# A change to a kernel

A Trainium2 kernel in raw Bass. Each change is traced through the code before it is run; then its result is given, and at the end why.

## The inputs

From the reference program:

~~~python
kernel_name = 'mk_seq_preln_d2_jaxref_r4_7e42b8'
~~~

The reference program's inputs, by name, type and shape:

~~~text
L0_attn_x: float32 [8, 1024, 256]
L0_attn_w_qkv: float32 [256, 768]
L0_attn_w_out: float32 [256, 256]
L0_ffn_proj: float32 [256, 16]
L0_ffn_C1: float32 [16, 128]
L0_ffn_Win1: float32 [257, 128]
L0_ffn_Wout1: float32 [1024, 128]
L0_ffn_C2: float32 [16, 128]
L0_ffn_Win2: float32 [1025, 128]
L0_ffn_Wout2: float32 [256, 128]
L1_attn_Wq_down: float32 [256, 1024]
L1_attn_Wk_down: float32 [256, 1024]
L1_attn_Wv_down: float32 [256, 1024]
L1_attn_Wq_up_c: float32 [64, 8]
L1_attn_Wq_up_e: float32 [64, 8]
L1_attn_Wk_up_c: float32 [64, 8]
L1_attn_Wk_up_e: float32 [64, 8]
L1_attn_Wv_up: float32 [64, 16]
L1_attn_Wc: float32 [256, 256]
L1_ffn_Ws1: float32 [256, 128]
L1_ffn_Ws2: float32 [128, 256]
L1_ffn_W1: float32 [8, 256, 128]
L1_ffn_W2: float32 [8, 128, 256]
L1_ffn_Wr: float32 [256, 8]
~~~

## The kernel

This version passes the check below. Parts that the changes do not touch are left out, as marked.

~~~python
import concourse.bass as bass
from concourse import mybir
from concourse.alu_op_type import AluOpType as ALU
from contextlib import ExitStack
F32 = mybir.dt.float32
BF16 = mybir.dt.bfloat16
ACT = mybir.ActivationFunctionType
AX = mybir.AxisListType
P = 128
BANK = 512
LN_EPS = 1e-5
NEG = -1.0e30
LOWEST = -3.0e38
B, T, D = 8, 1024, 256
H = 16
DH = D // H
TT = T // P
KD = D // P
NC = T // BANK
TPC = TT // NC
L = 64
E0, R, O = 16, 128, 1024
OC = O // P
NE, FE = 8, 128
# ... lines 25 to 32 left out
ROWS = ROWS_S + NP
STACK_DMAS = 6
NBUF = 3
# ... lines 36 to 42 stand in the diff
SPREAD = 1.0
WEIGHT_LOADS = 15
FOLD_LOADS = 3 + 2 + 10
SETUP_COPIES = (11, 10)
PACK_S, PACK_T = True, True
BANKS = (0, 1, 2, 3, 4, 6, 7)
SETUP_BANKS = 5
# ... lines 50 to 55 stand in the diff
    return max(P * j, BANK * c), BANK * (c + 1)
def key_tiles(c):
    return range(TPC * (c + 1))
# ... lines 59 to 75 left out
def normalisation(n, b, c):
    return [([("rstd", n, b, c)], "+xn"), ([("norm", n, b, c, 0)], ""), ([("norm", n, b, c, 1)], ""),
            ([("xt", n, b, c, 0)], ""), ([("xt", n, b, c, 1)], "-xn")]
def projection(b, l, c):
    steps = normalisation(2 * l, b, c)
    for m in range(2):
        for w in range(2):
            steps += [([("qk_", b, l, c, m, w)], "" if m or w else "+scratch"), ([("qk", b, l, c, m, w)], "")]
    old = values_before(b, l, c)
    if old:
        steps.append(("after", ("pv", UNIT[old[0], old[1], NG - 1, old[2]], TT - 1)))
    for tp in range(TPC // 2):
        steps += [([("v_", b, l, c, tp)], ""), ([("v", b, l, c, tp)], "")]
    return steps + [("after", ("p2", b, l, c, 1, 0)), ("after", ("p2", b, l, c, 1, 1)), ([], "-scratch")]
def splits(b, l, c, w):
    steps = []
    for m in range(2):
        steps.append(("after", ("qk", b, l, c, m, w)))
        steps += [([(kind, b, l, c, m, w)], "") for kind in (("rot", "add", "p0") if l else ()) + ("rest", "p1", "p2")]
    return steps
def attended(b, l, c):
    steps = [([("yt", b, l, c, 0)], ""), ([("yt", b, l, c, 1)], "")]
    for tp in range(TPC // 2):
        steps += [([("ao_", b, l, c, tp)], ""), ([("ao", b, l, c, tp)], "")]
# ... lines 100 to 109 stand in the diff
    for tp in range(TPC // 2):
        steps.append(([("fo", b, c, tp)], "-scratch" if tp else ""))
# ... lines 112 to 118 stand in the diff
    before = [("after", ("out", n // NC, n % NC))] if n >= 0 else []
    return before + [([("load", b, c)], ""), ([("stat", b, c)], "")]
TIMES = {
    "most": (0.0, ("DVE", 0.19)), "mx": (0.0, ("POOL", 1.15)),
    "load": (0.0, ("SP", 6.0)), "stat": (0.0, ("DVE", 2.2)), "rstd": (0.0, ("POOL", 1.35)), "norm": (0.0, ("ACT", 0.8)),
    "xt": (0.44, ("ACT", 0.6)), "yt": (0.44, ("ACT", 0.6)), "qk_": (0.86,), "qk": (0.86, ("ACT", 0.9)),
# ... lines 125 to 141 stand in the diff
            for p, width in score_parts(i) for h in range(0, HG, packed(width))]
def packed(width):
    return {P: 4, 2 * P: 2}.get(width, 1) if PACK_S else 1
# ... lines 145 to 150 left out
def windows():
    out = [([], [], loaded(0, 0) + loaded(0, 1) + projection(0, 0, 0)), ([(0, 0, 0)], [], projection(0, 0, 1))]
    for b in range(B):
        more = b + 1 < B
        ahead = loaded(b + 1, 0) + projection(b + 1, 0, 0) if more else []
        second = (loaded(b + 1, 1) + projection(b + 1, 0, 1) if more else []) + [("after", ("fo", b, 1, 1))] + projection(b, 1, 1)
        first = [("after", ("fo", b, 0, 1))] + projection(b, 1, 0)
        if b:
            out.append(([(b, 0, 1)], attended(b, 0, 0) + attended(b - 1, 1, 0) + first_ffn(b, 0) + second_ffn(b - 1, 0), []))
            out.append(([(b - 1, 1, 1)], attended(b, 0, 1) + first_ffn(b, 1), first + ahead))
            out.append(([(b, 1, 0)] + ([(b + 1, 0, 0)] if more else []), attended(b - 1, 1, 1) + second_ffn(b - 1, 1), second))
        else:
            out.append(([(0, 0, 1)], attended(0, 0, 0) + first_ffn(0, 0), ahead + first))
            out.append(([(0, 1, 0), (1, 0, 0)], attended(0, 0, 1) + first_ffn(0, 1), second))
    out.append(([(B - 1, 1, 1)], attended(B - 1, 1, 0) + second_ffn(B - 1, 0), []))
    out.append(([], attended(B - 1, 1, 1) + second_ffn(B - 1, 1), []))
    return out
class Plan:
    def __init__(self):
        self.order, self.at = [], {}
        self.pe, self.busy = 0.0, {"ACT": 0.0, "DVE": 0.0, "POOL": 0.0, "SP": 0.0}
        self.chains, self.ready, self.locks = [[] for _ in range(5)], [0.0] * 5, {}
        self.free, self.used, self.place = [0.0 if b >= SETUP_BANKS else NEVER for b in BANKS], [0] * len(BANKS), {}
        self.ring, self.st, self.stepped, self.steps, self.pvs, self.held = [], [], 0, {}, [], []
        self.parts, self.rows, self.out, self.moving = {}, {}, {}, 0.0
        self.s_unit, self.s_items, self.waiting, self.outputs, self.s_first, self.loads = 0, score_items(0), [], [], {}, {}
        self.done, self.open, self.next_load = {}, [0, 0], 0
    def put(self, item, end):
        self.order.append(item)
        self.at[item] = end
# ... lines 181 to 202 left out
        for item in step[0]:
# ... lines 204 to 218 left out
    def give(self, n):
        items, lock = self.chains[n].pop(0)
        through = self.ready[n]
        start = self.ready[n]
        spent = 0.0
        for item in items:
# ... lines 225 to 246 left out
            if item[0] == "mx":
                self.waiting.append((item[1], time + MARGIN))
# ... lines 249 to 282 left out
    def score(self):
        item = self.s_items.pop(0)
        u, i, h, p = item[1:]
        width = dict(score_parts(i))[p]
# ... lines 287 to 327 left out
        self.steps[u, j] = end
# ... lines 329 to 342 left out
        if any(item not in self.at for item in values):
# ... lines 344 to 383 left out
def program_order():
# ... lines 385 to 402 left out
    while main or todo or any(plan.chains) or plan.held or plan.outputs:
# ... lines 404 to 444 left out
        if plan.waiting:
            choices.append((max(plan.waiting[0][1], plan.ring_time()), RANK['mt'], plan.max_rows, ()))
        if plan.outputs and plan.may_normalise(plan.outputs[0][0]):
            choices.append((max(plan.outputs[0][1], plan.ring_time()), RANK['nm'], plan.normalise, ()))
        for n in range(2, 5):
            if plan.head(n):
                choices.append((plan.chain_time(n), 9, "wait", ()))
        if plan.may_load(plan.next_load):
            choices.append((max(plan.parts[key] for key in needed(plan.next_load)), 9, "wait", ()))
        for n in range(2):
            time = plan.chain_time(n)
            if time is not None and not takes_time(plan.head(n)):
                choices.append((time, 9, "wait", ()))
# ... lines 458 to 510 left out
    for item in ORDER:
        if item[0] in kinds:
# ... lines 513 to 528 left out
for _kind, *_key in ORDER:
# ... lines 530 to 533 left out
    elif _kind == "fo" and _key[2] == TPC // 2 - 1:
        VAR[2, _key[0], _key[1]] = len(VAR)
ENT = ordinals("epow")
MT = ordinals("mt")
MOST = ordinals("most")
KEEP = ordinals("keep")
UP = ordinals("up")
# ... lines 541 to 549 left out
def turned_slot(key):
    return 1 if key[0] == "xt" and key[1] in (0, 2) else 0
def plan_transposed():
    before, kept, readers, last = {}, {}, {}, {}
    for item in ORDER:
        kind = item[0]
        if kind in ("xt", "yt") and item[4] == 0:
            key = item[:4]
            old = last.get(turned_slot(key))
            if old:
                before[key], kept[key] = readers[old], old
# ... lines 561 to 569 stand in the diff
    return before, kept
T_BEFORE, T_KEPT = plan_transposed()
def x_slot(b, c):
# ... lines 573 to 577 left out
def transformer_kernel(nc, x_d, w_qkv_d, w_out_d, proj_d, c1_d, win1_d, wout1_d, c2_d, win2_d, wout2_d,
                       wqd_d, wkd_d, wvd_d, wquc_d, wque_d, wkuc_d, wkue_d, wvu_d, wc_d,
                       ws1_d, ws2_d, w1_d, w2_d, wr_d, cos_d, sin_d, kidx_d, out_d):
    ctx = ExitStack()
    with ctx:
        def sb(name, shape, dt=F32):
            return ctx.enter_context(nc.sbuf_tensor(name, shape, dt))
# ... lines 585 to 587 left out
        turned = sb("turned", [P, 2, KD, BANK])
        scratch = sb("scratch", [P, 8, BANK])
# ... lines 590 to 606 left out
        shift = sb("shift", [P, 4 * NC, TPC])
        minus = sb("minus", [P, 4 * NC, TPC])
        neg_half = sb("neg_half", [P, TPC])
# ... lines 610 to 624 stand in the diff
        sin = sb("sin", [P, T])
        ident = sb("ident", [P, P])
        ident_b = sb("ident_b", [P, P], BF16)
        mask_b = sb("mask_b", [P, BANK], BF16)
        kidx = sb("kidx", [P, 2, E0])
# ... lines 630 to 638 stand in the diff
        flag = sb("flag", [1, 1])
        flag_i = sb("flag_i", [1, 1], mybir.dt.int32)
# ... lines 641 to 647 stand in the diff
        z2 = scratch[:, 7]
        flat = probs[:].rearrange("p a h t -> p (a h t)")
        down = flat[:, 0:3 * KD * H * L].rearrange("p (w k n) -> p w k n", w=3, k=KD)
        dT = flat[:, 3 * KD * H * L:].rearrange("p (i d) -> p i d", d=D)
        early = scratch[:, 4:8].rearrange("p a n -> p (a n)")
        wo1_s = early[:, 0:O].rearrange("p (o r) -> p o r", r=R)
        wo2_s = early[:, O:O + KD * R].rearrange("p (o r) -> p o r", r=R)
        up = early[:, O + KD * R:O + KD * R + 3 * 2 * DH].rearrange("p (w n) -> p w n", w=3)
# ... lines 656 to 659 left out
        kept_d = nc.dram_tensor("kept", [B, NC, P, KD, BANK], F32)
# ... lines 661 to 701 left out
        a_ready = sem("a_ready")
# ... lines 703 to 710 left out
        dve_chain = sem("dve_chain")
# ... lines 712 to 720 left out
        def written(eng, key):
            b, n = PLACE[key]
            eng.wait_ge(full[b], n + 1)
        def arrived(eng, key):
            written(eng, key)
            return t_bank[PLACE[key][0]]
        def read_out(key):
            return drained[PLACE[key][0]]
        def in_sbuf(eng, key):
            b, n = PLACE[key]
            eng.wait_ge(drained[b], n + 1)
# ... lines 732 to 742 left out
        def _(sp):
# ... lines 744 to 763 left out
            def load_stack(u):
# ... lines 765 to 768 left out
                if u >= NBUF:
                    written(sp, last_transposed(u - NBUF, key_tiles(UNITS[u - NBUF][3])[-1]))
                loaded, i, n = stk_loaded[u % NBUF], u % NBUF, BANK * (c + 1)
                heads = slice(HG * g, HG * (g + 1))
                q = q_d[b][l][heads, :, :, BANK * c:BANK * (c + 1)]
                for r in range(2):
                    rows = slice(ROWS_T * r, ROWS_T * (r + 1))
# ... lines 776 to 781 left out
            def load_max(u):
                in_sbuf(sp, ("mt", u))
                sp.dma_start(stk_q[ROWS_S:ROWS, u % NBUF], mT[:]).then_inc(m_loaded, 16)
            def keep(b, c):
                for kd in range(KD):
                    in_sbuf(sp, ("xt", 3, b, c, kd))
                sp.dma_start(kept_d[b, c], turned[:, turned_slot(("xt", 3))]).then_inc(kept, 16)
            def store_x(b, c):
                in_sbuf(sp, ("down", b, c, 1))
# ... lines 791 to 794 left out
            for w, d in enumerate((wqd_d, wkd_d, wvd_d)):
                sp.dma_start(down[:, w], d.rearrange("(k p) n -> p k n", p=P)).then_inc(fold_loaded, 16)
# ... lines 797 to 800 left out
            for odd in range(2):
                part = up[L * odd:L * (odd + 1), :, DH * odd:DH * (odd + 1)]
                sp.dma_start(part[:, 0, 0:hd], wquc_d).then_inc(fold_loaded, 16)
                sp.dma_start(part[:, 0, hd:DH], wque_d).then_inc(fold_loaded, 16)
                sp.dma_start(part[:, 1, 0:hd], wkuc_d).then_inc(fold_loaded, 16)
                sp.dma_start(part[:, 1, hd:DH], wkue_d).then_inc(fold_loaded, 16)
# ... lines 807 to 820 stand in the diff
            assert len(weights) == WEIGHT_LOADS
            late = [weights]
            def load_weights():
                for dst, src in late[0]:
                    sp.dma_start(dst, src).then_inc(w_loaded, 16)
            for kind, *key in ORDER:
# ... lines 827 to 837 left out
                elif kind == "keep":
                    keep(*key)
# ... lines 840 to 847 left out
            with sp.If(routed > 0):
# ... lines 849 to 851 left out
                for n in range(NC * B):
# ... lines 853 to 855 left out
                    sp.wait_ge(g_add, NE * (n + 1))
# ... lines 857 to 859 left out
        def _(pe):
            def claim(key):
                b, n = PLACE[key]
                if n:
                    pe.wait_ge(drained[b], n)
                return t_bank[b], full[b]
            def tile(key):
                b = PLACE[key][0]
                return t_bank[b], full[b]
            def xT(n, b, c, kd):
                return turned[:, turned_slot(("xt", n)), kd, :]
            def need_xT(n, b, c):
                for kd in range(KD):
                    in_sbuf(pe, ("xt", n, b, c, kd))
# ... lines 874 to 905 left out
            def score(u, i, h, p):
                c, slot = UNITS[u][3], u % NBUF
                width = dict(score_parts(i))[p]
# ... lines 909 to 926 left out
            def scores_t(u, j, h):
# ... lines 928 to 932 left out
                cols, width = slice(a - BANK * c, z - BANK * c), z - a
                for k in range(packed_t(j, c)):
                    ins = pe.matmul(out[:, width * k:width * (k + 1)], stk_k[0:ROWS, slot, h + k, P * j:P * (j + 1)],
                                    stk_q[0:ROWS, slot, h + k, cols], start=True, stop=True)
                ins.then_inc(done, 1)
            def weigh_values(u, j):
# ... lines 939 to 941 left out
                else:
                    in_sbuf(pe, last_transposed(u, j))
                if j == 0 and u:
                    pe.wait_ge(o_drained, u)
                if g == 0 and j % TPC == 0:
                    for tp in range(TPC // 2):
                        in_sbuf(pe, ("v", b, l, j // TPC, tp))
                a, z = query_range(j, c)
                cols, v = slice(a - BANK * c, z - BANK * c), v_slot(b, l, j // TPC)
# ... lines 951 to 954 left out
            def normalise(u):
                out, done = claim(("nm", u))
                pe.wait_ge(o_drained, u + 1)
                for i in range(TPC):
                    ins = pe.transpose(out[:, P * i:P * (i + 1)], oT[:, u % 2, P * i:P * (i + 1)], ident[:])
                ins.then_inc(done, 1)
            def transposed_y(b, l, c, kd):
                in_sbuf(pe, ("nm", LAST_UNIT[b, l, c]))
                pt, done = claim(("yt", b, l, c, kd))
                for i in range(TPC):
                    ins = pe.transpose(pt[:, P * i:P * (i + 1)], y[:, PASS[b, l, c] % 2, i, P * kd:P * (kd + 1)], ident[:])
                ins.then_inc(done, 1)
            def project_y(i, b, l, c, tp):
                key = ("ao", b, l, c, tp)
                if i == 0:
                    for kd in range(KD):
                        in_sbuf(pe, ("yt", b, l, c, kd))
                    claim(key)
                pt, done = tile(key)
                yT = turned[:, turned_slot(("yt", b))]
# ... lines 975 to 1001 stand in the diff
                    claim(key)
                pt, done = tile(key)
                ins = pe.matmul(pt, w[:, kd, :], xT(n, b, c, kd), start=kd == 0, stop=kd == KD - 1)
                if kd == KD - 1:
                    ins.then_inc(done, 1)
            def hidden(b, c, o):
                if o == 0:
                    in_sbuf(pe, ("h1", b, c))
                pt, done = claim(("hid", b, c, o))
                pe.matmul(pt, wout1T[:, P * o:P * (o + 1)], z1, start=True, stop=True).then_inc(done, 1)
            def second_product(b, c, k):
                in_sbuf(pe, ("hid", b, c, k))
                acc, done = claim(("z", b, c)) if k == 0 else tile(("z", b, c))
                pe.matmul(acc, win2[:, k, :], hsb[k % 3], start=k == 0, stop=k == OC - 1)\
                    .then_inc(h_used if k < OC - 1 else done, 1)
            def last_product(b, c, tp):
                in_sbuf(pe, ("z", b, c))
                pt, done = claim(("fo", b, c, tp))
                for i in range(2):
                    ins = by_token(pt, lambda kd: z2, lambda kd: wout2T[:], i, 2 * tp + i, 1)
                ins.then_inc(done, 1)
            def expert_down(b, c, tp):
                in_sbuf(pe, ("up", b, c))
                pt, done = claim(("down", b, c, tp))
                for i in range(2):
                    ins = by_token(pt, lambda kd: hq[:], lambda kd: ws2[:], i, 2 * tp + i, 1)
                ins.then_inc(done, 1)
            def largest_gate():
                pe.wait_ge(gap_ready, NC * B + 1)
                pt, done = claim(("flag",))
                pe.transpose(pt[0:1, 0:P], gtop[:], ident[:]).then_inc(done, 1)
            def fold():
# ... lines 1034 to 1043 left out
                for w in range(3):
# ... lines 1045 to 1061 left out
                    for kd in range(KD):
                        for a in range(2):
                            ins = pe.transpose(pt[:, D * kd + P * a:D * kd + P * (a + 1)], wT[:, a, P * kd:P * (kd + 1)], ident[:])
                    ins.then_inc(w_full, 1)
                for a in range(2):
                    pt = setup_bank()
                    for i in range(4):
                        ins = pe.transpose(pt[:, P * i:P * (i + 1)], wo1_s[:, 4 * a + i, :], ident[:])
                    ins.then_inc(w_full, 1)
                pt = setup_bank()
                for i in range(KD):
                    ins = pe.transpose(pt[:, P * i:P * (i + 1)], wo2_s[:, i, :], ident[:])
# ... lines 1074 to 1078 left out
            for item in ORDER:
                kind, *key = item
                if kind == "xt":
                    transposed_x(*key)
                elif kind in ("qk_", "qk"):
                    project_qk(kind == "qk", *key)
                elif kind in ("v_", "v"):
# ... lines 1086 to 1097 left out
                    normalise(*key)
                elif kind == "yt":
                    transposed_y(*key)
# ... lines 1101 to 1108 stand in the diff
                    gates(*key)
                elif kind in ("h1_", "h1"):
                    wide_product(kind == "h1", ("h1", *key), 1, *key, win1)
                elif kind == "hid":
                    hidden(*key)
                elif kind == "z":
# ... lines 1115 to 1122 stand in the diff
                    expert_down(*key)
                elif kind == "flag":
                    largest_gate()
# ... lines 1126 to 1128 left out
            with pe.If(routed > 0):
                pe.wait_ge(main_done, 3)
                pe.wait_ge(g_loaded, 32)
                for q, (b, c, e) in enumerate(ROUTED):
# ... lines 1133 to 1136 left out
                    for kd in range(KD):
                        ins = pe.matmul(bank[2], g_w1[:, e, kd, :], turned[:, 0, kd, :], start=kd == 0, stop=kd == KD - 1)
# ... lines 1139 to 1142 left out
                    for t in range(TPC):
                        ins = by_token(bank[t // 2], lambda kd: hq[:], lambda kd: g_w2[:, e, :], t % 2, t, 1)
                    ins.then_inc(g_down, 1)
        @block.scalar
        def _(act):
            def copy_turned(item):
                key, kd = item[:4], item[4]
                if kd == 0 and key in T_BEFORE:
                    b, n = PLACE[T_BEFORE[key]]
                    act.wait_ge(full[b], n + 1)
                    if T_KEPT[key][:2] == ("xt", 3):
                        act.wait_ge(kept, 16 * (KEEP["keep", T_KEPT[key][2], T_KEPT[key][3]] + 1))
                pt = arrived(act, item)
                act.activation(turned[:, turned_slot(key), kd, :], pt, ACT.Copy).then_inc(read_out(item), 1)
            normed = []
            def normalised(n, b, c, a):
                i, src = NC * n + c, x[:, x_slot(b, c)]
                if a == 0:
                    act.wait_ge(ln_rstd, LN["rstd", n, b, c] + 1)
                    if normed:
                        bk, k = PLACE["xt", *normed[-1], KD - 1]
# ... lines 1164 to 1169 left out
            def copy_q(item):
# ... lines 1171 to 1177 left out
                pt = arrived(act, item)
                if l == 0:
                    if o >= PRING:
                        parts_in_dram(act, o - PRING)
                    act.activation(parts[:, o % PRING, 0], pt, ACT.Copy).then_inc(part0_ready, 1)
                act.activation(qf[o % QRING], pt, ACT.Copy).then_inc(read_out(item), 1)
            def part0(*key):
# ... lines 1185 to 1188 left out
                act.activation(parts[:, o % PRING, 0], qf[o % QRING], ACT.Copy).then_inc(part0_ready, 1)
            def part1(*key):
                o = PROJ["qk", *key]
                act.wait_ge(rest_ready, REST["rest", *key] + 1)
                act.activation(parts[:, o % PRING, 1], qf[o % QRING], ACT.Copy).then_inc(part1_ready, 1)
            def copy_v(item):
# ... lines 1195 to 1200 left out
                pt = arrived(act, item)
                act.activation(vaug[:, v_slot(b, l, c), 2 * tp:2 * tp + 2, :, 0:DH],
                               pt.rearrange("p (t h d) -> p t h d", t=2, h=H), ACT.Copy).then_inc(read_out(item), 1)
            def exponentials(u, j, h):
# ... lines 1205 to 1208 left out
                cols = slice(a - BANK * c, z - BANK * c)
                k = packed_t(j, c)
                src = arrived(act, ("st", u, j, h))[:, 0:k * (z - a)].rearrange("q (k w) -> q k w", k=k)
                act.activation(probs[:, step % PBUF, h:h + k, cols], src, ACT.Exp, scale=SCALE)\
                    .then_inc(read_out(("st", u, j, h)), 1)
            def copy_o(u):
                act.wait_ge(pv_done, PV["pv", u, key_tiles(UNITS[u][3])[-1]] + 1)
# ... lines 1216 to 1221 stand in the diff
                    act.wait_ge(h_used, (OC - 1) * ENT["epow", b, c] + o - 2)
                act.activation(hsb[o % 3], arrived(act, item), ACT.Gelu).then_inc(read_out(item), 1)
            def fold():
                units = [0]
                def copy(dst, n=BANK):
# ... lines 1227 to 1234 left out
                    act.activation(dst, src, ACT.Copy).then_inc(w_drained[0], 1)
# ... lines 1236 to 1245 left out
            for item in ORDER:
# ... lines 1247 to 1249 left out
                elif kind in ("xt", "yt"):
# ... lines 1251 to 1259 left out
                elif kind == "p1":
                    part1(*key)
                elif kind == "st":
# ... lines 1263 to 1273 stand in the diff
                elif kind == "hid":
                    gelu(item)
                elif kind == "fo":
                    last_fo[0] = item
                elif kind == "gate":
                    act.wait_ge(gap_ready, UP["up", *key] + 1)
                    act.activation(zsm[:, 1, :], zsm[:, 0, :], ACT.Exp).then_inc(egap_ready, 1)
                elif kind == "up":
# ... lines 1282 to 1284 left out
                    pt = arrived(act, item)
# ... lines 1286 to 1297 left out
        def _(pool):
# ... lines 1299 to 1304 left out
            done(pool.memset(ident[:], 0.0))
            done(pool.affine_select(out=ident[:], in_=ident[:], compare_op=ALU.not_equal, fill=1.0, base=0,
# ... lines 1307 to 1317 left out
            def inverse_root(n, b, c):
# ... lines 1319 to 1322 left out
                pool.tensor_tensor(shift[:, i], minus[:, i], rstd[:, i], ALU.mult).then_inc(ln_rstd, 1)
            def times_cos(*key):
# ... lines 1325 to 1332 left out
                pool.tensor_tensor(qc[w], qf[o % QRING], cos[:, cols], ALU.mult).then_inc(cos_ready, 1)
# ... lines 1334 to 1372 left out
            for kind, *key in ORDER:
# ... lines 1374 to 1387 left out
                elif kind == "epow":
                    pool.wait_ge(ent_var, ENT["epow", *key] + 1)
                    pool.tensor_tensor(zsm[:, 2, :], zsm[:, 1, :], neg_half[:], ALU.pow).then_inc(ent_rstd, 1)
                elif kind == "eroot":
                    pool.wait_ge(delta_ready, ENT["epow", *key] + 1)
                    pool.tensor_tensor(zsm[:, 5, :], zsm[:, 4, :], half[:], ALU.pow).then_inc(root_ready, 1)
        @block.vector
        def _(dve):
# ... lines 1396 to 1415 left out
            def swap_pairs(*key):
# ... lines 1417 to 1425 left out
                dve.tensor_tensor(qs[w], qs[w], sin[:, BANK * key[2]:BANK * (key[2] + 1)], ALU.mult).then_inc(sin_ready, 1)
            def maximum(u, i, h, p):
# ... lines 1428 to 1430 left out
                width = dict(score_parts(i))[p]
                k = packed(width)
                tile, most = arrived(dve, item)[:, 0:k * width], mx[:, u % 2, h:h + k, i - TPC * c, p]
                if BANK * p + width == P * (i + 1) and k == 1:
                    dve.tensor_tensor_reduce(tile, tile, mask_b[:, BANK - width:BANK], 1.0, LOWEST, ALU.add, ALU.max, most)\
                        .then_inc(read_out(item), 1)
                else:
                    dve.tensor_reduce(most, tile.rearrange("q (k w) -> q k w", k=k), AX.X, ALU.max)\
                        .then_inc(read_out(item), 1)
            def greater(u):
                in_sbuf(dve, score_items(u)[-1])
                dve.tensor_tensor(mx[:, u % 2, :, :, 1], mx[:, u % 2, :, :, 0], mx[:, u % 2, :, :, 1], ALU.max).then_inc(most_ready, 1)
            def max_rows(u):
                pt = arrived(dve, ("mt", u))
                if MT["mt", u]:
                    dve.wait_ge(m_loaded, 16 * MT["mt", u])
                dve.tensor_copy(mT[:], pt[0:NP * HG, 0:BANK // 2].bitcast(BF16)).then_inc(read_out(("mt", u)), 1)
            def normalise(u):
                b, l, g, c = UNITS[u]
                k = PASS[b, l, c]
                if g == 0 and k >= 2:
                    bk, t = PLACE["yt", *PASSES[k - 2], KD - 1]
                    dve.wait_ge(full[bk], t + 1)
                if u:
                    in_sbuf(dve, ("nm", u - 1))
                src = arrived(dve, ("nm", u)).rearrange("q (t h v) -> q t h v", t=TPC, h=HG)
# ... lines 1457 to 1459 left out
                dve.tensor_tensor(dst, src[:, :, :, 0:DH], w, ALU.mult).then_inc(read_out(("nm", u)), 1)
            def add_to_x(item, b, c, tp):
                pt = arrived(dve, item)
                tiles = x[:, x_slot(b, c), 2 * tp:2 * tp + 2, :]
                dve.tensor_tensor(tiles, pt.rearrange("p (t d) -> p t d", t=2), tiles, ALU.add).then_inc(read_out(item), 1)
            def residual(item, n, b, c, tp):
                add_to_x(item, b, c, tp)
                in_sbuf(dve, item)
                statistics(n, c, x[:, x_slot(b, c)], range(2 * tp, 2 * tp + 2))
            def wide(v):
                return v.rearrange("p (t a) -> p t a", a=1).broadcast_to([P, TPC, E0])
            def every(v):
                return v.rearrange("p (a k) -> p a k", a=1).broadcast_to([P, TPC, E0])
            zs, zq = cum[:, 0, 0:TPC, :], cum[:, 0, TPC:2 * TPC, :]
# ... lines 1474 to 1480 stand in the diff
                in_sbuf(dve, item)
                link(dve.tensor_tensor(zt[:], zc[:], zc[:], ALU.mult))
                link(dve.tensor_reduce(zsm[:, 1, :], zt[:], AX.X, ALU.add))
                dve.tensor_scalar(zsm[:, 1, :], zsm[:, 1, :], 1.0 / E0, LN_EPS, ALU.mult, ALU.add).then_inc(ent_var, 1)
            def entmax(b, c, part):
                n = ENT["epow", b, c]
                if part == 1:
                    dve.wait_ge(ent_rstd, n + 1)
                    link(dve.scalar_tensor_tensor(zc[:], zc[:], 0.5, wide(zsm[:, 2, :]), ALU.mult, ALU.mult))
                    link(dve.tensor_reduce(zsm[:, 0, :], zc[:], AX.X, ALU.max))
                    link(dve.tensor_tensor(zc[:], zc[:], wide(zsm[:, 0, :]), ALU.subtract))
                elif part == 2:
                    for t in range(TPC):
                        ins = dve.max(zs[:, t, 0:8], zc[:, t, :])
                    link(ins)
                    for t in range(TPC):
                        ins = dve.match_replace(zt[:, t, :], zs[:, t, 0:8], zc[:, t, :], LOWEST)
# ... lines 1498 to 1501 left out
                elif part == 3:
                    link(dve.tensor_tensor(zq, zs, zs, ALU.mult))
                    a = cum[:, 0]
                    for r, s in enumerate((1, 2)):
                        z = cum[:, 1 + r % 2]
                        dve.tensor_copy(z[:, :, 0:s], a[:, :, 0:s])
                        link(dve.tensor_tensor(z[:, :, s:E0], a[:, :, s:E0], a[:, :, 0:E0 - s], ALU.add))
                        a = z
                elif part == 4:
                    a = cum[:, 2]
                    for r, s in enumerate((4, 8)):
                        z = cum[:, 1 + r % 2]
                        dve.tensor_copy(z[:, :, 0:s], a[:, :, 0:s])
                        link(dve.tensor_tensor(z[:, :, s:E0], a[:, :, s:E0], a[:, :, 0:E0 - s], ALU.add))
                        a = z
                    inv = kidx[:, 1, :].rearrange("p (a k) -> p a k", a=1).broadcast_to([P, 2 * TPC, E0])
                    link(dve.tensor_tensor(cum[:, 1], a, inv, ALU.mult))
                    link(dve.tensor_tensor(zt[:], mean, mean, ALU.mult))
                    link(dve.tensor_tensor(zt[:], zt[:], square, ALU.subtract))
                    link(dve.tensor_tensor(zt[:], zt[:], one_k, ALU.add))
                elif part == 5:
                    link(dve.tensor_scalar(zt[:], zt[:], 1e-34, None, ALU.max))
                    link(dve.tensor_tensor(zw[:], mean, zs, ALU.subtract))
                    link(dve.scalar_tensor_tensor(zw[:], zw[:], 0.0, zw[:], ALU.max, ALU.mult))
# ... lines 1526 to 1528 left out
                    link(dve.tensor_tensor(zt[:], zw[:], zt[:], ALU.mult))
                    dve.tensor_reduce(zsm[:, 4, :], zt[:], AX.X, ALU.add).then_inc(delta_ready, 1)
                    link(dve.tensor_tensor(zw[:], zw[:], mean, ALU.mult))
                    link(dve.tensor_reduce(zsm[:, 3, :], zw[:], AX.X, ALU.add))
                    link(dve.tensor_tensor(zc[:], zc[:], wide(zsm[:, 3, :]), ALU.subtract))
# ... lines 1534 to 1547 stand in the diff
                    ins = dve.max(zt[:, t, 0:8], zc[:, t, 0:NE])
                link(ins)
                dve.tensor_tensor(zsm[:, 0, :], zt[:, :, 1], zt[:, :, 0], ALU.subtract).then_inc(gap_ready, 1)
            def gates(b, c):
                g = gate[:, b, TPC * c:TPC * (c + 1)]
                dve.wait_ge(egap_ready, UP["up", b, c] + 1)
# ... lines 1554 to 1556 left out
                link(dve.tensor_tensor(g, zc[:, :, 0:NE], zt[:, :, 0:1].broadcast_to([P, TPC, NE]), ALU.is_ge))
                link(dve.tensor_tensor(g, g, zsm[:, 2, :].rearrange("p (t a) -> p t a", a=1).broadcast_to([P, TPC, NE]), ALU.mult))
                n = UP["up", b, c]
# ... lines 1560 to 1562 left out
            def square_relu(item):
                n = UP[item]
                pt = arrived(dve, item)
                dve.wait_ge(relu_ready, n + 1)
                if n:
                    bk, k = PLACE["down", *sorted_up[n - 1], 1]
                    dve.wait_ge(full[bk], k + 1)
                dve.scalar_tensor_tensor(hq[:], pt, 0.0, hr[:], ALU.max, ALU.mult).then_inc(hq_ready, 1)
                dve.wait_ge(hq_ready, n + 1)
                dve.sem_inc(read_out(item), 1)
            sorted_up = [item[1:] for item in UP]
            def any_routed(item):
                pt = arrived(dve, item)
# ... lines 1576 to 1578 left out
                dve.sem_inc(read_out(item), 1)
            def fold():
# ... lines 1581 to 1593 left out
                        copy(dT[:, 2 * a:2 * a + 2, :])
                    copy(wT)
                    copy(wqkv[1][:, :, D * w:D * (w + 1)])
# ... lines 1597 to 1602 stand in the diff
                dve.memset(stk_k[ROWS_A:P, i, :, :], -1.0)
            dve.memset(o_bank, 0.0)
            dve.wait_ge(pool_chain, 8)
            dve.drain().then_inc(ready0, 1)
            for item in ORDER:
# ... lines 1608 to 1627 left out
                elif kind == "fo":
                    residual(item, 2, *key)
                elif kind == "logit":
                    centred_logits(item)
                elif kind == "ent":
                    entmax(*key)
                elif kind == "h1":
# ... lines 1635 to 1638 left out
                elif kind == "route":
# ... lines 1640 to 1651 left out
            with dve.If(routed > 0):
                for q, (b, c, e) in enumerate(ROUTED):
                    dve.wait_ge(g_relu, q + 1)
                    dve.scalar_tensor_tensor(hq[:], bank[2], 0.0, hr[:], ALU.max, ALU.mult).then_inc(g_square, 1)
# ... lines 1656 to 1694 left out
~~~

## The check

Each version is built for the chip and then run in the instruction-level simulator with its race detector on. The run must end, and the outputs must be finite and agree with the reference within bounds. A version can fail by a data race, a semaphore race, a deadlock, NaN or inf, wrong values, a read of memory that it has not written, or a refusal by the build. The simulator fills memory that was never written with NaN and refuses most reads of bytes that still belong to an earlier tile.

## Change 1, to the kernel above

~~~diff
--- before.py
+++ after.py
@@ -36,7 +36,11 @@
 PBUF = 4
 PRING = 4
 QRING, SRING = 4, 2
+S_BANKS = (0, 1, 2)
+ST_BANKS = (3, 4)
 O_BANK = 5
+X_BANKS = (6, 7)
+LAG = 2
 LEAD = 9.0
 PACE = 0.9
 DENSE = 2.0
@@ -50,6 +54,7 @@
 S_MOST, ST_MOST = 4, 3
 MARGIN = 2.0
 HOLD = 0
+STRIP = 32
 def score_parts(i):
     return [(p, min(BANK, P * (i + 1) - BANK * p)) for p in range(NC) if P * (i + 1) > BANK * p]
 def query_range(j, c):
@@ -100,10 +105,10 @@
     return [("after", ("nm", UNIT[b, l, NG - 1, c]))] + steps
 def first_ffn(b, c):
     steps = normalisation(1, b, c)
-    steps += [([("logit_", b, c)], ""), ([("logit", b, c)], ""), ([("epow", b, c)], "")]
+    steps += [([("lg", b, c)], ""), ([("logit", b, c)], ""), ([("epow", b, c)], "")]
     steps += [([("ent", b, c, k)], "") for k in range(1, 6)]
     steps += [([("eroot", b, c)], ""), ([("ent", b, c, 6)], ""), ([("at", b, c)], "+scratch"),
-              ([("g", b, c, 0)], ""), ([("g", b, c, 1)], ""), ([("h1_", b, c)], ""), ([("h1", b, c)], "")]
+              ([("g", b, c, 0), ("g", b, c, 1)], ""), ([("h1_", b, c)], ""), ([("h1", b, c)], "")]
     for o in range(OC + 1):
         steps += [([("hid", b, c, o)], "+gelu" if o == 0 else "")] if o < OC else []
         steps += [([("z", b, c, o - 1)], "-gelu" if o == OC else "")] if o else []
@@ -112,7 +117,7 @@
     return steps
 def second_ffn(b, c):
     return normalisation(3, b, c) + [
-        ([("keep", b, c)], ""), ([("route_", b, c)], ""), ([("route", b, c)], ""), ([("up_", b, c)], ""), ([("up", b, c)], ""),
+        ([("keep", b, c)], ""), ([("rt", b, c)], ""), ([("route", b, c)], ""), ([("up_", b, c)], ""), ([("up", b, c)], ""),
         ([("gate", b, c)], ""), ([("down", b, c, 0)], ""), ([("down", b, c, 1), ("out", b, c)], "")]
 def loaded(b, c):
     n = NC * b + c - X_SLOTS
@@ -125,17 +130,17 @@
     "rot": (0.0, ("DVE", 1.5), ("POOL", 1.0)), "add": (0.0, ("POOL", 1.2)), "p0": (0.0, ("ACT", 0.63)),
     "rest": (0.0, ("POOL", 1.16)), "p1": (0.0, ("ACT", 0.63)), "p2": (0.0, ("POOL", 1.16)),
     "v_": (0.86,), "v": (0.86, ("ACT", 0.6)), "ao_": (0.86,), "ao": (0.86, ("DVE", 1.9)),
-    "logit_": (0.89,), "logit": (0.89, ("DVE", 1.7)), "epow": (0.0, ("POOL", 1.0)), "ent": (0.0, ("DVE", 1.6)),
-    "eroot": (0.0, ("POOL", 1.0)), "at": (0.44, ("ACT", 0.6)), "g": (1.05, ("ACT", 0.6)), "h1_": (0.86,),
+    "lg": (0.55, ("ACT", 0.3)), "logit": (0.11, ("DVE", 1.7)), "epow": (0.0, ("POOL", 1.0)), "ent": (0.0, ("DVE", 1.6)),
+    "eroot": (0.0, ("POOL", 1.0)), "at": (0.44, ("ACT", 0.6)), "g": (0.55, ("ACT", 0.6)), "h1_": (0.86,),
     "h1": (0.86, ("DVE", 0.75)), "hid": (0.86, ("ACT", 0.6)), "z": (0.86,), "fo": (0.86, ("DVE", 1.9)),
-    "keep": (0.0,), "route_": (0.89,), "route": (0.89, ("DVE", 1.1)), "up_": (0.86,), "up": (0.86, ("ACT", 0.6), ("DVE", 0.75)),
+    "keep": (0.0,), "rt": (0.55, ("ACT", 0.3)), "route": (0.11, ("DVE", 1.1)), "up_": (0.86,), "up": (0.86, ("ACT", 0.6), ("DVE", 0.75)),
     "gate": (0.0, ("ACT", 0.3), ("DVE", 1.6)), "down": (0.86, ("DVE", 0.7)), "out": (0.0,),
 }
 OVERLAP = {"ACT": 0.1, "DVE": 0.08, "POOL": 0.0, "SP": 0.0}
 SEEN = 0.06
 HOP = 0.2
 NEVER = 1e9
-TILES = ("xt", "yt", "qk_", "v_", "ao_", "logit_", "at", "g", "h1_", "fo", "route_", "up_", "down")
+TILES = ("xt", "yt", "qk_", "v_", "ao_", "lg", "logit", "at", "g", "h1_", "fo", "rt", "route", "up_", "down")
 def score_items(u):
     b, l, g, c = UNITS[u]
     return [("s", u, i, h, p) for i in reversed(range(TPC * c, TPC * (c + 1)))
@@ -561,9 +566,9 @@
             last[turned_slot(key)] = key
         if kind in ("qk", "v"):
             readers["xt", 2 * item[2], item[1], item[3]] = item
-        elif kind in ("logit", "h1"):
+        elif kind in ("lg", "h1"):
             readers["xt", 1, item[1], item[2]] = item
-        elif kind in ("route", "up"):
+        elif kind in ("rt", "up"):
             readers["xt", 3, item[1], item[2]] = item
         elif kind == "ao":
             readers["yt", item[1], item[2], item[3]] = item
@@ -610,15 +615,15 @@
         half = sb("half", [P, TPC])
         wqkv = [sb(f"wqkv{l}", [P, KD, 3 * D]) for l in range(2)]
         wo = [sb(f"wo{l}", [P, KD, D]) for l in range(2)]
-        projw = sb("projw", [P, KD, E0])
-        c12 = sb("c12", [E0, 2, R])
+        projw = sb("projw", [P, KD, STRIP])
+        c12 = sb("c12", [STRIP + E0, R])
         win1 = sb("win1", [P, KD, R])
         bias1 = sb("bias1", [P, 1])
         wout1T = sb("wout1T", [R, O])
         win2 = sb("win2", [P, OC, R])
         bias2 = sb("bias2", [P, 1])
         wout2T = sb("wout2T", [R, D])
-        wr = sb("wr", [P, KD, NE])
+        wr = sb("wr", [P, KD, STRIP])
         ws1 = sb("ws1", [P, KD, FE])
         ws2 = sb("ws2", [P, D])
         cos = sb("cos", [P, T])
@@ -630,9 +635,10 @@
         zsm = sb("zsm", [P, 6, TPC])
         zc = sb("zc", [P, TPC, E0])
         zt = sb("zt", [P, TPC, E0])
-        zu = sb("zu", [P, TPC, E0])
+        narrow = sb("narrow", [P, P])
         zw = sb("zw", [P, TPC, E0])
         cum = sb("cum", [P, 3, 2 * TPC, E0])
+        zu = cum[:].rearrange("p a t e -> p (a t e)")[:, 0:TPC * (STRIP + E0)].rearrange("p (t e) -> p t e", t=TPC)
         gate = sb("gate", [P, B, TT, NE])
         gmax = sb("gmax", [P, NC * B])
         gtop = sb("gtop", [P, 1])
@@ -641,7 +647,7 @@
         qf = [scratch[:, i] for i in range(QRING)]
         qs = [scratch[:, QRING + i] for i in range(SRING)]
         qc = [scratch[:, QRING + SRING + i] for i in range(SRING)]
-        aT = scratch[0:E0, 0]
+        aT = scratch[0:STRIP + E0, 0]
         gsb = [scratch[:, 1], scratch[:, 2]]
         z1 = scratch[:, 3]
         hsb = [scratch[:, 4 + i] for i in range(3)]
@@ -807,14 +813,14 @@
                 sp.dma_start(part[:, 2], wvu_d).then_inc(fold_loaded, 16)
             weights = [
                 (wo[0][:], w_out_d.rearrange("(k p) n -> p k n", p=P)),
-                (projw[:], proj_d.rearrange("(k p) n -> p k n", p=P)),
-                (c12[:, 0], c1_d), (c12[:, 1], c2_d),
+                (projw[:, :, 0:E0], proj_d.rearrange("(k p) n -> p k n", p=P)),
+                (c12[0:E0], c1_d), (c12[STRIP:STRIP + E0], c2_d),
                 (win1[:], win1_d[0:D, :].rearrange("(k p) r -> p k r", p=P)),
                 (bias1[:], win1_d[D:D + 1, :].rearrange("a r -> r a")),
                 (win2[:], win2_d[0:O, :].rearrange("(o p) r -> p o r", p=P)),
                 (bias2[:], win2_d[O:O + 1, :].rearrange("a r -> r a")),
                 (wo[1][:], wc_d.rearrange("(k p) n -> p k n", p=P)),
-                (wr[:], wr_d.rearrange("(k p) n -> p k n", p=P)),
+                (wr[:, :, 0:NE], wr_d.rearrange("(k p) n -> p k n", p=P)),
                 (ws1[:], ws1_d.rearrange("(k p) f -> p k f", p=P)),
                 (ws2[:], ws2_d), (cos[:], cos_d), (sin[:], sin_d), (kidx[:], kidx_d),
             ]
@@ -975,27 +981,29 @@
                 ins = by_token(pt, lambda kd: yT[:, kd, :], lambda kd: wo[l][:, kd, :], i, 2 * tp + i, KD)
                 if i:
                     ins.then_inc(done, 1)
-            def small_product(a, key, n, b, c, w, width):
-                if a == 0:
-                    need_xT(n, b, c)
-                    claim(key)
-                pt, done = tile(key)
-                for i in range(2 * a, 2 * a + 2):
-                    for kd in range(KD):
-                        ins = pe.matmul(pt[:, width * i:width * (i + 1)], xT(n, b, c, kd)[:, P * i:P * (i + 1)], w[:, kd, :],
+            def narrow_product(key, n, b, c, w):
+                need_xT(n, b, c)
+                pt, done = claim(key)
+                for kd in range(KD):
+                    for t in range(TPC):
+                        ins = pe.matmul(pt[STRIP * t:STRIP * (t + 1), 0:P], w[:, kd, :], xT(n, b, c, kd)[:, P * t:P * (t + 1)],
                                         start=kd == 0, stop=kd == KD - 1)
-                if a:
-                    ins.then_inc(done, 1)
+                ins.then_inc(done, 1)
+            def by_tokens_again(key, source):
+                in_sbuf(pe, source)
+                pt, done = claim(key)
+                pe.transpose(pt[:, 0:P], narrow[:], ident[:]).then_inc(done, 1)
             def transposed_a(b, c):
                 pe.wait_ge(a_ready, ENT["epow", b, c] + 1)
                 pt, done = claim(("at", b, c))
                 for i in range(TPC):
-                    ins = pe.transpose(pt[0:E0, P * i:P * (i + 1)], zu[:, i, :], ident[:])
+                    ins = pe.transpose(pt[0:STRIP + E0, P * i:P * (i + 1)], zu[:, i, :], ident[:])
                 ins.then_inc(done, 1)
             def gates(b, c, n):
                 in_sbuf(pe, ("at", b, c))
                 pt, done = claim(("g", b, c, n))
-                pe.matmul(pt, c12[:, n, :], aT, start=True, stop=True).then_inc(done, 1)
+                strip = slice(STRIP * n, STRIP * n + E0)
+                pe.matmul(pt, c12[strip], aT[strip], start=True, stop=True).then_inc(done, 1)
             def wide_product(kd, key, n, b, c, w):
                 if kd == 0:
                     need_xT(n, b, c)
@@ -1101,8 +1109,10 @@
                 elif kind in ("ao_", "ao"):
                     pe.wait_ge(w_loaded, 16 * WEIGHT_LOADS)
                     project_y(kind == "ao", *key)
-                elif kind in ("logit_", "logit"):
-                    small_product(kind == "logit", ("logit", *key), 1, *key, projw, E0)
+                elif kind == "lg":
+                    narrow_product(item, 1, *key, projw)
+                elif kind == "logit":
+                    by_tokens_again(item, ("lg", *key))
                 elif kind == "at":
                     transposed_a(*key)
                 elif kind == "g":
@@ -1115,8 +1125,10 @@
                     second_product(*key)
                 elif kind == "fo":
                     last_product(*key)
-                elif kind in ("route_", "route"):
-                    small_product(kind == "route", ("route", *key), 3, *key, wr, NE)
+                elif kind == "rt":
+                    narrow_product(item, 3, *key, wr)
+                elif kind == "route":
+                    by_tokens_again(item, ("rt", *key))
                 elif kind in ("up_", "up"):
                     wide_product(kind == "up", ("up", *key), 3, *key, ws1)
                 elif kind == "down":
@@ -1216,6 +1228,12 @@
                 if u >= 2:
                     written(act, ("nm", u - 2))
                 act.activation(oT[:, u % 2], o_bank, ACT.Copy).then_inc(o_drained, 1)
+            last_narrow = []
+            def copy_narrow(item):
+                if last_narrow:
+                    written(act, last_narrow[-1])
+                last_narrow.append(("logit" if item[0] == "lg" else "route", *item[1:]))
+                act.activation(narrow[:], arrived(act, item)[:, 0:P], ACT.Copy).then_inc(read_out(item), 1)
             def gelu(item):
                 b, c, o = item[1:]
                 if o >= 3:
@@ -1263,11 +1281,13 @@
                     exponentials(*key)
                 elif kind == "o":
                     copy_o(*key)
+                elif kind in ("lg", "rt"):
+                    copy_narrow(item)
                 elif kind == "at":
                     done = len([1 for it in ORDER[:ORDER.index(item)] if it[0] == "p2"])
                     act.wait_ge(parts_ready, done)
                     pt = arrived(act, item)
-                    act.activation(aT, pt[0:E0, :], ACT.Copy).then_inc(read_out(item), 1)
+                    act.activation(aT, pt[0:STRIP + E0, :], ACT.Copy).then_inc(read_out(item), 1)
                 elif kind == "g":
                     pt = arrived(act, item)
                     act.activation(gsb[key[2]], pt, ACT.Copy).then_inc(read_out(item), 1)
@@ -1474,7 +1494,7 @@
             mean, square = cum[:, 1, 0:TPC, :], cum[:, 1, TPC:2 * TPC, :]
             one_k, count = every(kidx[:, 1, :]), every(kidx[:, 0, :])
             def centred_logits(item):
-                pt = arrived(dve, item)[:, 0:TPC * E0].rearrange("p (t e) -> p t e", t=TPC)
+                pt = arrived(dve, item)[:, 0:P].rearrange("p (t e) -> p t e", t=TPC)[:, :, 0:E0]
                 link(dve.tensor_reduce(zsm[:, 0, :], pt, AX.X, ALU.add))
                 link(dve.tensor_scalar(zsm[:, 0, :], zsm[:, 0, :], 1.0 / E0, None, ALU.mult))
                 dve.tensor_tensor(zc[:], pt, wide(zsm[:, 0, :]), ALU.subtract).then_inc(read_out(item), 1)
@@ -1534,14 +1554,15 @@
                 else:
                     dve.wait_ge(root_ready, n + 1)
                     link(dve.tensor_tensor(zc[:], zc[:], wide(zsm[:, 5, :]), ALU.add))
-                    dve.scalar_tensor_tensor(zu[:], zc[:], 0.0, zc[:], ALU.max, ALU.mult).then_inc(a_ready, 1)
+                    dve.scalar_tensor_tensor(zu[:, :, 0:E0], zc[:], 0.0, zc[:], ALU.max, ALU.mult)
+                    dve.scalar_tensor_tensor(zu[:, :, STRIP:], zc[:], 0.0, zc[:], ALU.max, ALU.mult).then_inc(a_ready, 1)
             def gated(item, bias, gate_item, dst):
                 pt = arrived(dve, item)
                 in_sbuf(dve, gate_item)
                 dve.scalar_tensor_tensor(dst, pt, bias[:, 0:1], gsb[gate_item[3]], ALU.add, ALU.mult).then_inc(read_out(item), 1)
             def router(item):
                 b, c = item[1:]
-                pt = arrived(dve, item)[:, 0:TPC * NE].rearrange("p (t e) -> p t e", t=TPC)
+                pt = arrived(dve, item)[:, 0:P].rearrange("p (t e) -> p t e", t=TPC)[:, :, 0:NE]
                 dve.tensor_copy(zc[:, :, 0:NE], pt).then_inc(read_out(item), 1)
                 in_sbuf(dve, item)
                 for t in range(TPC):
@@ -1597,6 +1618,8 @@
                 for a in range(2):
                     copy(wout1T[:, BANK * a:BANK * (a + 1)])
                 copy(wout2T[:], D)
+            for w in (projw, wr):
+                dve.memset(w[:], 0.0)
             dve.memset(up, 0.0).then_inc(up_zeroed, 1)
             dve.memset(vaug[:], 1.0)
             for i in range(NBUF):
~~~

### Trace

1. The hunks in order.
   - Constants `S_BANKS`, `ST_BANKS`, `X_BANKS`, `LAG` and `STRIP = 32` appear; only `STRIP` has a printed use.
   - `first_ffn`: `logit_`/`logit` becomes `lg`/`logit`, and the two `g` items share one step.
   - `second_ffn`: `route_` becomes `rt`.
   - `TIMES`/`TILES`: `lg`, `logit`, `rt` and `route` each get a PSUM bank of their own.
   - `plan_transposed`: the readers of `turned` are now `lg` and `rt`.
   - Buffers: `projw` and `wr` are padded to 32 columns, `c12` becomes `[48, 128]`, `narrow` is new, `zu` becomes a view of `cum`, and `aT` has 48 partitions.
   - SP: the weight DMAs write only the used columns.
   - PE: `narrow_product`, `by_tokens_again`, a 48-column `transposed_a`, and row strips in `gates`.
   - ACT: `copy_narrow`, and `aT` copied at 48 rows.
   - DVE: strided reads of logits and routes, two writes of `zu`, and memsets of `projw` and `wr`.

2. Shapes of `narrow_product`. TT=8, NC=2, TPC=4, KD=2. The output is `pt[STRIP * t:STRIP * (t + 1), 0:P]`: partitions 0:32, 32:64, 64:96 and 96:128 by 128 columns. `w[:, kd, :]` is [128, 32], and the moving operand is [128, 128] from `turned`. M=32 and N=128 agree with the output. The Trainium skill, on TensorE, takes the column tile from the output's start partition and allows 0/32/64/96, so t=3 at partition 96 is legal.

3. Does `start` in one strip destroy another strip's sum? The order is kd=0 for t=0,1,2,3 with start, then kd=1 for t=0..3 with stop. Four groups are open in one bank at once. The skill's PSUM page makes the zero region the bank by the 32-partition quadrants written, and calls groups in different quadrants of a bank independent. Each strip is exactly one quadrant, so t=1's start leaves strip 0's bits set. All strips contract over K=128, so there are no differing row tiles here. The last matmul (kd=1, t=3) carries the increment, and matmuls complete in program order.

4. Values after turning back. ACT copies `[:, 0:P]` into `narrow`, where row 32t+e, column p holds logit e of token 128t+p. The transpose yields `pt[p, 32t+e]`. DVE reads `[:, 0:P]` as (t e) with t=4, so e=32, and keeps 0:16, or 0:8 for the router. Both agree with the old layout `[p, t, e]`. All 128 rows of `narrow` are written because M is 32, provided the padded weights were written.

5. Who writes the pad of `projw` and `wr`? `for w in (projw, wr): dve.memset(w[:], 0.0)` covers all 64 floats per partition of each. SP then writes `projw[:, :, 0:E0]` and `wr[:, :, 0:NE]`. Can the memset land after the DMA? The memsets precede `dve.memset(up, 0.0).then_inc(up_zeroed, 1)` on DVE, whose queue is strict FIFO. SP also DMAs into `up`, so it needs that semaphore before the `part[...]` loads. The wait itself is presumably in left-out lines 797-800. The `weights` loads are issued after those parts on the same SP program. PE's `ao` waits for `16 * WEIGHT_LOADS`, and `attended` comes before `first_ffn` in the chain. The list still counts 15: wo0, projw, two c12, win1, bias1, win2, bias2, wo1, wr, ws1, ws2, cos, sin, kidx.

6. Reuse of `narrow`. First `lg`: `last_narrow` is empty, so there is no wait and no earlier reader. Second trip: ACT waits on `written(act, last_narrow[-1])`, the full count of the preceding `logit` or `route` bank, which the PE transpose raises on completion. The stored key is `("logit", b, c)` or `("route", b, c)`, both in `TILES` and so expected in `PLACE`. PE reads `narrow` only after `in_sbuf(pe, source)`, the increment on ACT's copy. The same holds at the last `rt`. Each wait points to an earlier entry of `ORDER`, which every engine follows, so no cycle forms.

7. `zu` over `cum`: 4·48=192 floats out of 3·8·16=384. It covers `cum[:, 0]` (128: `zs`, `zq`) and the first 64 of `cum[:, 1]`, which is `mean`. Are those still needed in part 6? Part 6 reads `zc` and `zsm[:, 5]` only; `mean` is last read, in printed lines, in part 5's `link(dve.tensor_tensor(zw[:], zw[:], mean, ALU.mult))`. Lines 1526-1528 are left out, but they stand before that read.

8. Does PE still read `zu` when the next `entmax` writes `zs`? Formerly the next overwrite was at part 6; now it is part 2 of the next pair, by `dve.max(zs[:, t, 0:8], ...)`. In between stands this pair's `h1` on DVE: `gated` does `in_sbuf(dve, gate_item)` for a `g` item. That is raised by ACT after the `g` matmul, which waited on `at` in SBUF, which followed the last transpose. The `first_ffn` lists are printed one after another in the windows' first chain, so the next `ent` follows `h1`. The gap closes through that wait. The exact `h1` call is in left-out lines 1635-1638, but either `gate_item` implies `at`.

9. Columns 16:32 of `zu` are never written by part 6. They hold old `cum` values: for t=0, floats 16..31, which are `zs` of t=1; for t=3, floats 160..175, in `mean`. Part 3 squares all of `zs`, so the passing code needs it written; `mean` is written in part 4. They are finite, so the transpose brings no NaN into `aT`. They land in `aT` rows 16..31, and `gates` reads only rows 0:16 and 32:48. Rows 16..31 of `c12` are unwritten and never read.

10. The two `zu` writes: only the second raises `a_ready`. On a strict FIFO queue its completion follows the first's, and their bytes (0:16 and 32:48 of each 48) are disjoint. The first `zu` write follows a `link` on the `zc` add.

11. `gates`: n=1 uses `c12[32:48]` and `aT[32:48]`, both starting at partition 32 with K=16, a legal row tile. Could g0 and g1 collide as different row tiles in one bank? Each claims its own tile; if a bank recurs, `claim` waits for `drained`. Both strips of `aT` hold the same activations, since each comes from the same `zc` expression. `c1` sits at row 0 and `c2` at row 32, matching n.

12. `aT` on 48 partitions overlays `scratch[:, 0]`, formerly `qf[0]`. ACT still waits `parts_ready` for all earlier `p2` before writing. The next `qf[0]` write is ACT's own, after it has waited for both `g` products.

13. `turned` reuse: `lg` then `h1` overwrite `readers["xt", 1, ...]`; the last in order is `h1`. `rt` then `up` likewise. PE's completion order makes the last reader enough.

14. Space: `narrow` +512, `projw` +128, `wr` +192, `c12` −512, `zu` −256: net +64 bytes per partition.

15. Weighing. No fault is established. The riskiest access is the `zu` view of `cum`, closed by `in_sbuf(dve, gate_item)` in `gated`; next is the pad memset, ordered by `up_zeroed`. Remaining doubt is in the left-out planner lines that handle tile kinds, and a possible hidden use of `zu`. The forecast is a pass.

Verdict before the run: it passes the check (chance of passing: 80 in 100).

### Result

The version passed the check.

## Why change 1 passed

A near version failed with a data race:

~~~text
RaceCondition: Single-core race (core 0)
READ(cum) without proper synchronization with prior op WRITE(cum) which is DVE instruction #274, but this READ is only synchronized with DVE instructions through #273.
Prior Instruction I-42394 : DVE TensorScalarPtr wait:S[dve_chain]>=23 out=[dt.float32@cum_set+32:[[384, 128], [48, 4], [1, 16]]] in=[dt.float32@zc_set:[[64, 128], [1, 64]], 0, dt.float32@zc_set:[[64, 128], [1, 64]]] op0=AluOpType.max reverse0=False op1=AluOpType.mult reverse1=False apply_transpose=False is_tensor_scalar_addr=False is_scalar_tensor_tensor=True is_tensor_tensor_scan=False negate_second_output=False  update:S[a_ready]++1
[cut]
~~~

From that version to this one:

~~~diff
--- before.py
+++ after.py
@@ -1556,5 +1556,5 @@
                     link(dve.tensor_tensor(zc[:], zc[:], wide(zsm[:, 5, :]), ALU.add))
                     dve.scalar_tensor_tensor(zu[:, :, 0:E0], zc[:], 0.0, zc[:], ALU.max, ALU.mult)
-                dve.scalar_tensor_tensor(zu[:, :, STRIP:], zc[:], 0.0, zc[:], ALU.max, ALU.mult).then_inc(a_ready, 1)
+                    dve.scalar_tensor_tensor(zu[:, :, STRIP:], zc[:], 0.0, zc[:], ALU.max, ALU.mult).then_inc(a_ready, 1)
             def gated(item, bias, gate_item, dst):
                 pt = arrived(dve, item)
~~~

Likely the easiest place to break is the pair of `zu` writes, because `zu` is now a view of `cum`. It covers `cum[:, 0]` (`zs`, `zq`) and the first half of `cum[:, 1]` (`mean`), and parts 2 to 5 read those bytes. Both writes stand in the `else` branch, after the last printed use of `mean` in part 5. The second carries the only printed `.then_inc(a_ready, 1)`, once per pass, which matches PE's `pe.wait_ge(a_ready, ENT["epow", b, c] + 1)`.

In the near version that second write stood outside the branch, so it ran after every part. The message's write fits: its output starts at `cum_set+32` with shape [48, 4], [1, 16], which is `zu[:, :, STRIP:]`, and it updates `a_ready`. It is not a `link`, so the last chain wait before the next part ends one instruction short: "only synchronized with DVE instructions through #273", while the write is #274. The reader is cut off; likely it is part 3's `dve.tensor_tensor(zq, zs, zs, ALU.mult)` after part 2's stray write. The code also shows six `a_ready` increments per pass there, though the message does not report that.

The rule comes from the message: a read must be synchronized with the write before it. The Trainium skill, on VectorE, agrees that a read right after a write on that engine can be stale with no semaphore between them.

On a chip. No chip run of this version is shown, and a pass in the simulator leaves that open.

The trace in hindsight. Steps 7, 8 and 10 decided it: `zu` is written after the last printed read of `mean`, released once by `a_ready`, and `in_sbuf(dve, gate_item)` holds back the next `zs`. The recounts agree: 192 of 384 floats, 15 weight loads, +64 bytes.

Step 10 never asked how often the second write runs per pass, which is what the near version broke. Step 15 ranked the `gated` wait first instead.

Step 5 presumed the `up_zeroed` wait, and steps 7 and 8 touched left-out lines 1526-1528 and 1635-1638. The pass settles those doubts, and the one about the planner, for the simulator only.

To carry over. When a scratch buffer becomes a view of another live buffer, check in which pass of a multi-part routine each write to it runs, that every same-engine read after it waits for it, and that its semaphore rises as often as its waiter counts.
